# A change to a kernel

A Trainium2 kernel in raw Bass. Each change is traced through the code before it is run; then its result is given, and at the end why.

## The inputs

From the reference program:

~~~python
kernel_name = 'mk_gnn_preln_d2_gnn_r8_3ab9ff'
~~~

The reference program's inputs, by name, type and shape:

~~~text
x: float32 [12500, 64]
src: int32 [400000]
dst: int32 [400000]
edge_attr_64: float32 [400000, 64]
edge_weight: float32 [400000]
L0_gnn_W: float32 [64, 64]
L0_gnn_b: float32 [64]
L1_gnn_global_attr: float32 [512, 64]
L1_gnn_W1: float32 [192, 64]
L1_gnn_b1: float32 [64]
L1_gnn_W2: float32 [64, 64]
L1_gnn_b2: float32 [64]
L1_gnn_W3: float32 [64, 64]
L1_gnn_b3: float32 [64]
L1_gnn_g1: float32 [64]
L1_gnn_bt1: float32 [64]
L1_gnn_g2: float32 [64]
L1_gnn_bt2: float32 [64]
L1_gnn_g3: float32 [64]
L1_gnn_bt3: float32 [64]
~~~

## The kernel

This version passes the check below. Parts that the changes do not touch are left out, as marked.

~~~python
import concourse.bass as bass
from concourse import mybir
from contextlib import ExitStack
N = 12500
E = 400000
D = 64
P = 128
B = -(-N // P)
LAST = N - (B - 1) * P
NPAD = B * P
T = 25
CH = P * T
C = E // CH
G = 5
GT = T // G
TG = 16
GG = 4
GTG = TG // GG
EG = C * P * TG
TA = 18
NT = (E - EG) // P
NB = -(-NT // TA)
TL = NT - (NB - 1) * TA
SPAN = 7
TF = NT // C
W = D + 1
K = GT
R = NPAD + P
NG = 7
GB = B // NG
GC = GB * D
GP = GB // 2
COLS = B // 2 * P
BAD = P - LAST
HALF = GC // 2
KEY = SPAN * B
KH = KEY // 2
RA = TA * SPAN
OUTSIDE = 16384.0
EPS = 1e-5
assert C * CH == E and C % 2 == 1 and B % (2 * NG) == 0 and T % K == 0
assert NT * P == E - EG and TF * C == NT and 2 * TL == TA and RA <= P and NB == (C + 1) // 2
def gnn_kernel(nc, x, src, dst, ea, ew, w0, b0, gattr, w1, b1, w2, b2, w3, b3, g1, bt1, g2, bt2, g3, bt3, out):
    f32, bf16, i32 = mybir.dt.float32, mybir.dt.bfloat16, mybir.dt.int32
    ALU, ACT, AX = mybir.AluOpType, mybir.ActivationFunctionType, mybir.AxisListType
# ... lines 46 to 56 left out
    h_tab = nc.dram_tensor("h_tab", [P, B * D], f32).ap()
    h_rows = h_tab.rearrange("p (b d) -> (p b) d", d=D)
    sum_tab = nc.dram_tensor("sum_tab", [K * R, W], f32).ap()
    span_d = nc.dram_tensor("span_d", [C, 4], i32).ap()
    base_d = nc.dram_tensor("base_d", [C, 2], f32).ap()
    ctx = ExitStack()
    with ctx:
        def sb(name, shape, dt=f32):
            return ctx.enter_context(nc.sbuf_tensor(name, shape, dt))
        def sem(name):
            return ctx.enter_context(nc.semaphore(name))
        big = sb("big", [P, B * D + 10 * GC])
        X = big[:, 0:B * D]
# ... lines 70 to 72 left out
        TD, TW, TGD = T * D, T * W, TG * D
        ea_s = rows_sb[:, 0:2 * TD].rearrange("p (q n) -> p q n", q=2)
        ust = rows_sb[:, 2 * TD:2 * TD + 2 * TW].rearrange("p (q n) -> p q n", q=2)
        gat = rows_sb[:, 2 * TD + 2 * TW:2 * TD + 2 * TW + 2 * TGD].rearrange("p (q n) -> p q n", q=2)
        tg = rows_sb[:, :].rearrange("p (q k n) -> p q k n", q=2, k=K)
        H = Rl
        src_i = sb("src_i", [P, 2, T], i32)
        dst_i = sb("dst_i", [P, 2, TG], i32)
        gsrc_i = sb("gsrc_i", [P, 2, TG], i32)
        ew_s = sb("ew_s", [P, 2, TG])
        gidx = sb("gidx", [P, 2, TG], i32)
        sidx = sb("sidx", [P, 2, T], i32)
        hi_i = sb("hi_i", [P, T], i32)
        lo_i = sb("lo_i", [P, T], i32)
        hi_f = sb("hi_f", [P, T])
        lo_f = sb("lo_f", [P, T])
        src_f = sb("src_f", [P, T])
        row_f = sb("row_f", [P, T])
        flag = sb("flag", [P, T])
        parts = sb("parts", [P, P], bf16)
        partsT = sb("partsT", [2 * T, P], bf16)
        pw_s = sb("pw_s", [P, T])
        Mt = sb("Mt", [P, 2, GT * P], bf16)
        drel = sb("drel", [P, TG])
        ghi_i = sb("ghi_i", [P, TG], i32)
        glo_i = sb("glo_i", [P, TG], i32)
        ghi_f = sb("ghi_f", [P, TG])
        glo_f = sb("glo_f", [P, TG])
        St = sb("St", [P, GG, GTG * P], bf16)
        ea_p = sb("ea_p", [P, 3, T, W], bf16)
        msg_p = sb("msg_p", [P, TG, 3, D], bf16)
        wsum = sb("wsum", [P, D])
        iota_i = sb("iota_i", [P, P], i32)
        iota_f = sb("iota_f", [P, P])
        iota_b = sb("iota_b", [P, P], bf16)
        mod_i = sb("mod_i", [P, P], i32)
        mod_f = sb("mod_f", [P, P])
        pid_i = sb("pid_i", [P, 1], i32)
        pid_f = sb("pid_f", [P, 1])
        pmod_i = sb("pmod_i", [P, 1], i32)
        pmod_f = sb("pmod_f", [P, 1])
        kmod = sb("kmod", [P, 1])
        spare_row = sb("spare_row", [P, 1])
        ident = sb("ident", [P, P])
        ident_b = sb("ident_b", [P, P], bf16)
        fold = sb("fold", [P, P])
        before = sb("before", [P, P])
        sel_i = rows_sb[0:2 * T, 2 * TD:2 * TD + T * P].bitcast(i32)
        sel = sb("sel", [2 * T, T * P], bf16)
        pw_i = sb("pw_i", [P, 1], i32)
        pw_b = sb("pw_b", [P, 1], i32)
        pw_h = sb("pw_h", [P, 1], bf16)
        pw_f = pw_b[:, :].bitcast(f32)
        thr = sb("thr", [P, 1])
        dst_all = rows_sb[0:C, 2 * TD + 2 * TW:2 * TD + 2 * TW + P * TG].bitcast(i32)
        mm_i = sb("mm_i", [P, 2], i32)
        mm_f = sb("mm_f", [P, 1])
        mm_s = sb("mm_s", [P, 2], i32)
        span_f = sb("span_f", [P, 4])
        span_i = sb("span_i", [P, 4], i32)
        base_f = sb("base_f", [P, 2])
        spans = sb("spans", [1, C * 4], i32)
        bases = sb("bases", [P, 2 * C])
        Wd = sb("Wd", [P, 5, P])
        w1c = sb("w1c", [D, P])
        gcol = sb("gcol", [D, 1])
        brow = sb("brow", [P, D])
        vecs = sb("vecs", [P, 9])
        Ws = sb("Ws", [P, P])
        node_sb = big[:, B * D:B * D + 10 * GC]
        pairs_sb = node_sb[:, 0:8 * GC].rearrange("p (k q n) -> p k q n", k=4, q=2)
        hg, xc, sq, hT = pairs_sb[:, 0], pairs_sb[:, 1], pairs_sb[:, 2], pairs_sb[:, 3]
        ve = node_sb[:, 9 * GC:10 * GC]
        A = big[:, 0:TA * KEY]
        A_rows = A.rearrange("p (r h) -> p r h", h=B)
        dst_rest = node_sb[0:NB, 10 * GC - TA * P:10 * GC].bitcast(i32)
        Sf = node_sb[:, 0:TF * P]
        arow_i = sb("arow_i", [TA, 3, P], i32)
        ahl_i = sb("ahl_i", [TA, 2, P], i32)
        arow = sb("arow", [TA, 3, P])
        abase_i = sb("abase_i", [TA, 1], i32)
        abase = sb("abase", [TA, 1])
        acol = sb("acol", [P, 3 * TA])
        aw_b = sb("aw_b", [P, 3, TA], bf16)
        aw_f = sb("aw_f", [P, 3, TA])
        khot = sb("khot", [P, 2, KEY], bf16)
        wlo = sb("wlo", [P, 2, 3, P], bf16)
        iota_k = sb("iota_k", [P, KEY], mybir.dt.float16)
        rown = sb("rown", [P, 1])
        rown2 = sb("rown2", [P, 1])
        roh = sb("roh", [P, 2 * P])
        M_sb = sb("M_sb", [P, D])
        tile_of = sb("tile_of", [TA, RA])
        slot_of = sb("slot_of", [P, 1])
        outs = sb("outs", [P, 2])
        tmm_i = sb("tmm_i", [NB, 2, TA], i32)
        tmm_f = sb("tmm_f", [NB, 2, TA])
        bmm_i = sb("bmm_i", [NB, 2], i32)
        bmm_s = sb("bmm_s", [NB, 2], i32)
        bmm_f = sb("bmm_f", [NB, 2])
        badf = sb("badf", [NB, 3])
        ones = sb("ones", [NB, P])
        nf_f = sb("nf_f", [1, 1])
        nf_i = sb("nf_i", [1, 1], i32)
        tio_i = arow_i
        iotak_i = node_sb[:, 0:KEY].bitcast(i32)
        slot_i = node_sb[:, KEY:KEY + RA].bitcast(i32)
        slot_f = node_sb[:, 2 * KEY:2 * KEY + RA]
        slot_m = node_sb[:, 3 * KEY:3 * KEY + RA]
        ln_s = sb("ln_s", [P, GB])
        ln_m = sb("ln_m", [P, GB])
        ln_v = sb("ln_v", [P, 2, GB])
        ln_r = sb("ln_r", [P, 2, GB])
        ln_q = sb("ln_q", [P, GB])
        eps_t = sb("eps_t", [P, 1])
        rc = sb("rc", [P, GB])
        tsum = sb("tsum", [P, GB * W])
        st = sb("st", [P, 16])
        bias = sb("bias", [P, 3])
        PS = ctx.enter_context(nc.psum_tensor("PS", [P, 8 * 512], f32))
        def bank(n, width, parts_n=P):
            return PS[0:parts_n, n * 512:n * 512 + width]
        bc_ps = [bank(0, GT * P), bank(2, GT * P)]
        u_ps = [bank(4, GT * W), bank(5, GT * W)]
        pw_ps = [PS[:, n * 512 + GT * W:n * 512 + GT * W + GT] for n in (4, 5)]
        win_ps = bank(6, 3 * D)
        A_ps = [bank(0, KH), bank(2, KH)]
        M_ps = bank(7, D, RA)
        aw_ps = PS[:, 7 * 512 + P:7 * 512 + 2 * P]
        aT_ps = PS[:, 6 * 512 + 384:6 * 512 + 384 + 3 * TA]
        ab_ps = PS[0:RA, 6 * 512 + 440:6 * 512 + 441]
        f_ps = bank(6, D)
        ptT_ps = PS[:, 6 * 512 + 444:6 * 512 + 508].bitcast(bf16)
        T_ps = [PS[:, j * 128:(j + 1) * 128] for j in range(GP)]
        T_all = PS[:, 0:GC]
        V_ps = [PS[:, 1024 + j * 128:1024 + (j + 1) * 128] for j in range(GP)]
        V_all = PS[:, 1024:1024 + GC]
        Z_ps = [bank(4, HALF), bank(5, HALF)]
        small_ps = bank(6, 8)
        s_in = sem("inputs_loaded")
        s_w = sem("weights_loaded")
        s_da = sem("dst_loaded")
        s_zero = sem("zeros_ready")
        s_iota = sem("iotas_ready")
        s_const = sem("constants_ready")
        s_sp = sem("spans_in_sbuf")
        s_spo = sem("spans_stored")
        s_spl = sem("spans_loaded")
        s_nw = sem("window_counts_ready")
        s_cum = sem("windows_summed")
        s_xc = sem("centred")
        s_sq = sem("squared")
        s_var = sem("variance_ready")
        s_std = sem("deviation_ready")
        s_h = sem("h_ready")
        s_hTp = sem("h_transposed")
        s_hTs = sem("h_transposed_in_sbuf")
        s_Hp = sem("h_table_product")
        s_Hs = sem("h_table_rows_in_sbuf")
        s_Ho = [sem("h_table_stored_even"), sem("h_table_stored_odd")]
        s_ldA = [sem("edges_loaded_even"), sem("edges_loaded_odd")]
        s_ldB = [sem("dst_weights_loaded_even"), sem("dst_weights_loaded_odd")]
        s_parts = sem("src_parts_ready")
        s_pT = sem("src_parts_transposed")
        s_pTs = sem("src_parts_transposed_in_sbuf")
        s_gidx = sem("gather_rows_ready")
        s_er = sem("edge_parts_rounded")
        s_ed = sem("edge_rests_ready")
        s_mr = sem("message_parts_rounded")
        s_md = sem("message_rests_ready")
        s_bc = sem("src_broadcast")
        s_M = sem("masks_ready")
        s_U = sem("duplicates_summed")
        s_Us = sem("sums_in_sbuf")
        s_sidx = sem("scatter_rows_ready")
        s_pace = sem("pool_passed_a_wait")
        s_free = sem("scatter_slots_free")
        s_g = [sem("gathered_even"), sem("gathered_odd")]
        s_tab = [sem(f"table_{k}_added") for k in range(K)]
        s_S = sem("window_one_hots_ready")
        s_Sm = sem("window_product")
        s_acc = sem("window_taken")
        s_win = sem("chunk_windows_done")
        s_al = sem("batch_loaded")
        s_ak = sem("batch_keys_ready")
        s_at = sem("batch_transposed")
        s_kh = sem("key_one_hots_ready")
        s_ap = sem("tile_weights_product")
        s_ke = sem("tile_weights_in_sbuf")
        s_Hd = sem("batch_rows_product")
        s_Ms = sem("batch_rows_in_sbuf")
        s_ro = sem("row_one_hots_ready")
        s_aw = sem("batch_product")
        s_fok = sem("extra_buffers_free")
        s_fl = sem("extra_edges_loaded")
        s_fg = sem("extra_gather_rows_ready")
        s_fd = sem("extra_gathered")
        s_fs = sem("extra_one_hots_ready")
        s_fm = sem("extra_product")
        s_rest = sem("first_pass_done")
        s_tg = [sem("table_group_loaded_even"), sem("table_group_loaded_odd")]
        s_v = sem("mean_edges_ready")
        s_vTp = sem("mean_edges_transposed")
        s_vTs = sem("mean_edges_transposed_in_sbuf")
        s_z = sem("layer_product")
        s_r = sem("layer_activated")
        s_sum = sem("layer_summed")
        s_tot = sem("layer_total")
        s_mean = sem("layer_mean")
        s_dev = sem("layer_deviations")
        s_vp = sem("layer_deviations_summed")
        s_vt = sem("layer_variance_total")
        s_vs = sem("layer_variance")
        s_sd = sem("layer_std")
        s_bn = sem("norm_ready")
        s_bp = sem("next_bias_product")
        s_wr = sem("next_weights_ready")
        s_b1 = sem("first_bias_ready")
        s_y = sem("normed_ready")
        s_yT = sem("normed_transposed")
        s_o = sem("out_rows_ready")
        s_out = [sem("out_stored_even"), sem("out_stored_odd")]
        block = ctx.enter_context(nc.Block())
        @block.sync
        def _(sp):
            def load_edges(c, q):
                rows = ds(c * P, P)
                sp.dma_start(src_i[:, q, :], src_v[rows, :]).then_inc(s_ldA[q], 16)
                sp.dma_start(gsrc_i[:, q, :], gsrc_v[rows, :]).then_inc(s_ldA[q], 16)
                sp.dma_start(ea_s[:, q, :], ea_v[rows, :]).then_inc(s_ldA[q], 16)
            def load_dst(c, q):
                rows = ds(c * P, P)
                sp.dma_start(dst_i[:, q, :], dst_v[rows, :]).then_inc(s_ldB[q], 16)
                sp.dma_start(ew_s[:, q, :], ew_v[rows, :]).then_inc(s_ldB[q], 16)
            load_edges(0, 0)
            load_edges(1, 1)
            sp.wait_ge(s_zero, 1)
            def load_x():
                sp.dma_start(X[:, 0:(B - 1) * D].rearrange("p (b d) -> p b d", d=D),
                             x[0:(B - 1) * P, :].rearrange("(b p) d -> p b d", p=P)).then_inc(s_in, 16)
                sp.dma_start(X[0:LAST, (B - 1) * D:B * D], x[(B - 1) * P:N, :]).then_inc(s_in, 16)
            load_x()
            for n, w in enumerate((w0, w1[0:D, :], w1[D:2 * D, :], w2, w3)):
                for o in (0, D):
                    sp.dma_start(Wd[o:o + D, n, o:o + D], w).then_inc(s_w, 16)
            with nc.allow_non_contiguous_dma(reason="columns of 64 values"):
                for n, v in enumerate((b1, b2, b3, g1, g2, g3, bt1, bt2, bt3)):
                    for o in (0, D):
                        sp.dma_start(vecs[o:o + D, n:n + 1], v.rearrange("(d o) -> d o", o=1)).then_inc(s_w, 16)
                sp.dma_start(gcol[:, :], gattr[0:1, :].rearrange("o d -> d o")).then_inc(s_w, 16)
            for o in (0, D):
                sp.dma_start(w1c[:, o:o + D], w1[2 * D:3 * D, :]).then_inc(s_w, 16)
            sp.dma_start(brow[:, :], b0.rearrange("(o d) -> o d", o=1).broadcast_to([P, D])).then_inc(s_w, 16)
            sp.dma_start(dst_all, dst_chunks).then_inc(s_da, 16)
            sp.dma_start(dst_rest[0:NB - 1, :], dst_batches).then_inc(s_da, 16)
            for h in range(2):
                sp.dma_start(dst_rest[NB - 1:NB, h * TL * P:(h + 1) * TL * P], dst_last).then_inc(s_da, 16)
            load_dst(0, 0)
            def load_batch(b):
                sp.wait_ge(s_ak, b + 1)
                for n in range(3):
                    sp.dma_start(arow_i[:, n, :], rest[n].bitcast(i32)[ds(b * TA, TA), :] if n == 2 else rest[n][ds(b * TA, TA), :]).then_inc(s_al, 16)
            load_batch(0)
            for i in range(NG):
                sp.wait_ge(s_Hs, i + 2)
                sp.dma_start(h_tab[:, i * GC:(i + 1) * GC], H[:, i * GC:(i + 1) * GC]).then_inc(s_Ho[i % 2], 16)
            sp.wait_ge(s_sp, 1)
            sp.dma_start(span_d, span_i[0:C, :]).then_inc(s_spo, 16)
            sp.dma_start(base_d, base_f[0:C, :]).then_inc(s_spo, 16)
            sp.wait_ge(s_spo, 32)
            sp.dma_start(spans[:, :], span_d.rearrange("(o c) f -> o (c f)", o=1)).then_inc(s_spl, 16)
            with nc.allow_non_contiguous_dma(reason="one row for all partitions"):
                sp.dma_start(bases[:, :], base_d.rearrange("(o c) f -> o (c f)", o=1).broadcast_to([P, 2 * C])).then_inc(s_spl, 16)
            def load_next(c, q):
                sp.wait_ge(s_sidx, c - 1)
                load_edges(c, q)
                sp.wait_ge(s_win, c)
                load_dst(c - 1, 1 - q)
            with sp.Fori(0, (C - 3) // 2) as i:
                load_next(2 * i + 2, 0)
                load_batch(i + 1)
# ... lines 354 to 356 left out
            for n in range(3):
                for h in range(2):
                    last = rest[n][(NB - 1) * TA:NT, :]
                    sp.dma_start(arow_i[h * TL:(h + 1) * TL, n, :], last.bitcast(i32) if n == 2 else last).then_inc(s_al, 16)
            sp.wait_ge(s_win, C)
            load_dst(C - 1, 0)
# ... lines 363 to 374 left out
            def load_tables(i, q):
                for k in range(K):
                    sp.dma_start(tg[:, q, k, :], tabs[:, k, ds(i * GB * W, GB * W)]).then_inc(s_tg[q], 16)
# ... lines 378 to 397 left out
        def _(pool):
# ... lines 399 to 401 left out
            nc.gpsimd.iota(sel_i, pattern=[[1, T], [0, P]], base=0, channel_multiplier=0).then_inc(s_iota, 1)
            nc.gpsimd.iota(tio_i[:, 0, 0:RA].rearrange("p (t d) -> p t d", d=SPAN), pattern=[[1, TA], [0, SPAN]], base=0, channel_multiplier=0)
            nc.gpsimd.iota(slot_i[:, :], pattern=[[0, TA], [1, SPAN]], base=0, channel_multiplier=0)
            nc.gpsimd.iota(iotak_i[:, :], pattern=[[1, KEY]], base=0, channel_multiplier=0).then_inc(s_iota, 1)
# ... lines 406 to 412 left out
                for t in range(T):
                    k, g = t % K, t // K
                    pool.wait_ge(s_tab[k], 16 * (G * c + g) + 16)
                    pool.sem_inc(s_pace, 1)
                    pool.indirect_dma_start(
                        out=sum_tab, out_offset=bass.IndirectOffsetOnAxis(ap=sidx[:, q, t:t + 1], axis=0),
                        in_=ust[:, q, t * W:(t + 1) * W], in_offset=None,
                        element_offset=k * R * W, compute_op=ALU.add).then_inc(s_tab[k], 16)
                    if t == K - 1 and not first:
                        pool.sem_inc(s_free, 1)
            def gather(c, q):
                pool.wait_ge(s_gidx, c + 1)
                pool.wait_ge(s_win, c + 1)
                pool.sem_inc(s_pace, 1)
                for t in range(TG):
                    pool.indirect_dma_start(
                        out=gat[:, q, t * D:(t + 1) * D], out_offset=None, in_=h_rows,
                        in_offset=bass.IndirectOffsetOnAxis(ap=gidx[:, q, t:t + 1], axis=0)).then_inc(s_g[q], 16)
            scatter(0, 0, first=True)
            scatter(1, 1)
            pool.wait_ge(s_nw, 1)
            pool.wait_ge(s_Ho[0], 16 * 4)
            pool.wait_ge(s_Ho[1], 16 * 3)
            gather(0, 0)
            gather(1, 1)
            with pool.Fori(0, (C - 3) // 2) as i:
                gather(2 * i + 2, 0)
                scatter(2 * i + 2, 0)
                gather(2 * i + 3, 1)
                scatter(2 * i + 3, 1)
            gather(C - 1, 0)
            scatter(C - 1, 0)
            extra = pool.value_load(nf_i[0:1, 0:1], min_val=0, max_val=C)
            with pool.If(extra > 0), pool.Fori(0, extra) as i:
                pool.wait_ge(s_fg, i + 1)
                pool.sem_inc(s_pace, 1)
                for t in range(TF):
                    pool.indirect_dma_start(
                        out=gat[:, 0, t * D:(t + 1) * D], out_offset=None, in_=h_rows,
                        in_offset=bass.IndirectOffsetOnAxis(ap=gidx[:, 0, t:t + 1], axis=0)).then_inc(s_fd, 16)
        @block.scalar
        def _(act):
            act.wait_ge(s_const, 1)
            def round_messages(c, q, k):
                act.wait_ge(s_md, 3 * c + k + 1)
                nc.scalar.copy(msg_p[:, :, k, :], gat[:, q, :].rearrange("p (t d) -> p t d", d=D)).then_inc(s_mr, 1)
            def stage(c, q, loads, messages=None):
                act.wait_ge(s_ldA[q], loads)
                for k in range(3):
                    if k:
                        act.wait_ge(s_ed, 2 * c + k)
                    nc.scalar.copy(ea_p[:, k, :, 0:D], ea_s[:, q, :].rearrange("p (t d) -> p t d", d=D)).then_inc(s_er, 1)
                act.wait_ge(s_free, c + 1)
                for g in range(G):
                    b = (q + g) % 2
                    if messages and g % 2 == 0:
                        round_messages(*messages, g // 2)
                    act.wait_ge(s_U, G * c + g + 3)
                    nc.scalar.copy(ust[:, q, g * GT * W:(g + 1) * GT * W], u_ps[b])
                    nc.scalar.copy(pw_s[:, g * GT:(g + 1) * GT], pw_ps[b]).then_inc(s_Us, 1)
            def square(n, q):
                act.wait_ge(s_xc, n + 1)
                nc.scalar.activation(sq[:, q, :], xc[:, q, :], ACT.Square).then_inc(s_sq, 1)
            def deviation(n, q):
                act.wait_ge(s_var, n + 1)
                nc.scalar.activation(ln_r[:, q, :], ln_v[:, q, :], ACT.Sqrt, bias=eps_t[:, :], scale=1.0 / D).then_inc(s_std, 1)
            def transposed_h(n):
                act.wait_ge(s_hTp, n + 1)
                nc.scalar.copy(hT[:, 0, :], T_all).then_inc(s_hTs, 1)
            def table_step(i, q):
                square(i + 1, 1 - q)
                deviation(i, q)
                transposed_h(i)
            stage(0, 0, 48)
            stage(1, 1, 48)
            square(0, 0)
            with act.Fori(0, (NG - 1) // 2) as i:
                table_step(2 * i, 0)
                table_step(2 * i + 1, 1)
            deviation(NG - 1, 0)
            transposed_h(NG - 1)
            def tile_weights(b, messages=None):
                for k in range(TA):
                    if messages and k % 3 == 0 and k < 9:
                        round_messages(*messages, k // 3)
                    for h in range(2):
                        act.wait_ge(s_ap, 2 * (TA * b + k) + h + 5)
                        nc.scalar.copy(A[:, k * KEY + h * KH:k * KEY + (h + 1) * KH], A_ps[h]).then_inc(s_ke, 1)
            def batch_rows(b):
                act.wait_ge(s_Hd, b + 1)
                nc.scalar.copy(M_sb[0:RA, :], M_ps).then_inc(s_Ms, 1)
            tile_weights(0, (0, 0))
            with act.Fori(0, (C - 3) // 2) as i:
                stage(2 * i + 2, 0, 48 * i + 96, (2 * i + 1, 1))
                stage(2 * i + 3, 1, 48 * i + 96)
                batch_rows(i)
                tile_weights(i + 1, (2 * i + 2, 0))
            stage(C - 1, 0, 48 * ((C + 1) // 2), (C - 2, 1))
            batch_rows(NB - 2)
            tile_weights(NB - 1)
            batch_rows(NB - 1)
            for k in range(3):
                round_messages(C - 1, 0, k)
            act.wait_ge(s_b1, 1)
            def first_layer(i):
                transposed_h(i + NG)
                act.wait_ge(s_vTp, i + 2)
                nc.scalar.copy(hT[:, 1, :], V_all).then_inc(s_vTs, 1)
                for h in range(2):
                    act.wait_ge(s_z, 2 * i + h + 1)
                    nc.scalar.activation(Rl[:, ds(i * GC + h * HALF, HALF)], Z_ps[h], ACT.Relu,
                                         bias=bias[:, 0:1]).then_inc(s_r, 1)
            square(NG, 0)
            with act.Fori(0, (NG - 1) // 2) as i:
                for q in range(2):
                    square(2 * i + q + NG + 1, 1 - q)
                    deviation(2 * i + q + NG, q)
                    first_layer(2 * i + q)
            deviation(2 * NG - 1, 0)
            first_layer(NG - 1)
            for n in range(3):
                if n:
                    act.wait_ge(s_wr, n)
                    with act.Fori(0, NG) as i:
                        for h in range(2):
                            act.wait_ge(s_z, 2 * NG * n + 2 * i + h + 1)
                            nc.scalar.activation(Rl[:, ds(i * GC + h * HALF, HALF)], Z_ps[h], ACT.Relu,
                                                 bias=bias[:, n:n + 1]).then_inc(s_r, 1)
                act.wait_ge(s_mean, n + 1)
                nc.scalar.activation(acc[:, 0:COLS - BAD], Rl[:, 0:COLS - BAD], ACT.Square, bias=st[:, 2:3],
                                     accum_out=st[:, 3:4])
                nc.scalar.activation(acc[0:D, COLS - BAD:COLS], Rl[0:D, COLS - BAD:COLS], ACT.Square,
                                     bias=st[0:D, 2:3], accum_out=st[0:D, 4:5]).then_inc(s_dev, 1)
                act.wait_ge(s_vs, n + 1)
                nc.scalar.activation(st[:, 7:8], st[:, 6:7], ACT.Sqrt, bias=eps_t[:, :], scale=1.0 / N).then_inc(s_sd, 1)
        @block.vector
        def _(dve):
            V = nc.vector
            def fence():
                V.drain()
            def by_block(a):
                return a.rearrange("p (b d) -> p b d", d=D)
            V.memset(acc[:, :], 0.0)
            V.memset(X[:, (B - 1) * D:B * D], 0.0)
            V.memset(Wd[:, :, :], 0.0)
            V.memset(ea_p[:, :, :, D:W], 0.0)
            fence()
            V.memset(ea_p[:, 0, :, D:W], 1.0)
            V.memset(st[:, :], 0.0)
            V.memset(base_f[:, :], 0.0)
            V.memset(parts[:, :], 0.0)
            V.memset(eps_t[:, :], EPS)
            V.drain().then_inc(s_zero, 1)
            V.memset(ones[:, :], 1.0)
            dve.wait_ge(s_iota, 2)
            V.tensor_copy(iota_f[:, :], iota_i[:, :])
            V.tensor_copy(iota_b[:, :], iota_i[:, :])
            V.tensor_copy(pid_f[:, :], pid_i[:, :])
            V.tensor_single_scalar(mod_i[:, :], iota_i[:, :], D - 1, ALU.bitwise_and)
            V.tensor_single_scalar(pmod_i[:, :], pid_i[:, :], D - 1, ALU.bitwise_and)
            V.tensor_single_scalar(pw_b[:, :], pw_i[:, :], 23, ALU.logical_shift_left)
            fence()
            V.tensor_copy(mod_f[:, :], mod_i[:, :])
            V.tensor_copy(pmod_f[:, :], pmod_i[:, :])
            V.tensor_scalar(kmod[:, :], pid_f[:, :], float(T), -float(T), ALU.is_ge, ALU.mult)
            V.tensor_scalar(spare_row[:, :], pid_f[:, :], float(NPAD), None, ALU.add)
            V.tensor_scalar(thr[:, :], pw_f, 2.5, None, ALU.mult)
            V.tensor_copy(pw_h[:, :], pw_f)
            V.tensor_scalar(ident[:, :], iota_f[:, :], pid_f[:, :], None, ALU.is_equal)
            V.tensor_scalar(ident_b[:, :], iota_f[:, :], pid_f[:, :], None, ALU.is_equal)
            V.tensor_scalar(before[:, :], iota_f[:, :], pid_f[:, :], None, ALU.is_gt)
            fence()
            V.tensor_tensor(kmod[:, :], kmod[:, :], pid_f[:, :], ALU.add)
            V.tensor_scalar(fold[:, :], mod_f[:, :], pmod_f[:, :], None, ALU.is_equal)
            fence()
            V.tensor_copy(iota_k[:, :], iotak_i)
            V.tensor_scalar(tile_of[:, :], tio_i[:, 0, 0:RA], pid_f[0:TA, :], None, ALU.is_equal)
            V.tensor_copy(slot_f, slot_i)
            V.tensor_scalar(slot_m, iota_f[:, 0:RA], pid_f[:, :], None, ALU.is_equal)
            V.tensor_scalar(outs[:, 1:2], pid_f[:, :], float(TL), OUTSIDE, ALU.is_ge, ALU.mult)
            fence()
# ... lines 594 to 612 left out
            def centre(i, q, second=False):
                xg = X[:, ds(i * GC, GC)]
                if second:
                    V.tensor_tensor(xg, xg, acc[:, ds(i * GC, GC)], ALU.add)
                    fence()
                V.tensor_reduce(ln_s[:, :], by_block(xg), AX.X, ALU.add)
                fence()
                V.tensor_scalar(ln_m[:, :], ln_s[:, :], 1.0 / D, None, ALU.mult)
                fence()
                V.tensor_tensor(by_block(xc[:, q, :]), by_block(xg), ln_m[:, :].unsqueeze(2).broadcast_to([P, GB, D]),
                                ALU.subtract).then_inc(s_xc, 1)
            def normalise(n, q):
                dve.wait_ge(s_sq, n + 1)
                V.tensor_reduce(ln_v[:, q, :], by_block(sq[:, q, :]), AX.X, ALU.add).then_inc(s_var, 1)
                dve.wait_ge(s_std, n + 1)
                V.reciprocal(ln_q[:, :], ln_r[:, q, :])
                fence()
                V.scalar_tensor_tensor(out=by_block(hg[:, q, :]), in0=by_block(xc[:, q, :]), scalar=0.0,
                                       in1=ln_q[:, :].unsqueeze(2).broadcast_to([P, GB, D]),
                                       op0=ALU.max, op1=ALU.mult).then_inc(s_h, 1)
            def table_rows(i):
                dve.wait_ge(s_Hp, i + 1)
                V.tensor_tensor(by_block(H[:, i * GC:(i + 1) * GC]), by_block(V_all),
                                brow[:, :].unsqueeze(1).broadcast_to([P, GB, D]), ALU.add).then_inc(s_Hs, 1)
# ... lines 637 to 649 left out
            def gather_rows(q, n, ready):
                V.tensor_single_scalar(ghi_i[:, 0:n], gsrc_i[:, q, 0:n], 7, ALU.arith_shift_right)
                V.tensor_single_scalar(glo_i[:, 0:n], gsrc_i[:, q, 0:n], P - 1, ALU.bitwise_and)
                fence()
                V.tensor_copy(ghi_f[:, 0:n], ghi_i[:, 0:n])
                V.tensor_copy(glo_f[:, 0:n], glo_i[:, 0:n])
                fence()
                V.scalar_tensor_tensor(out=gidx[:, q, 0:n], in0=glo_f[:, 0:n], scalar=float(B), in1=ghi_f[:, 0:n],
                                       op0=ALU.mult, op1=ALU.add).then_inc(ready, 1)
# ... lines 659 to 778 left out
            def batch(b, out_col=0, loads=None, message_args=None, before=None):
# ... lines 780 to 795 left out
                V.tensor_copy(acol[:, :], aT_ps)
                V.tensor_tensor(rown[0:RA, :], ab_ps, slot_of[0:RA, :], ALU.add)
                fence()
                w = acol[:, 2 * TA:3 * TA]
                V.tensor_scalar(rown[0:RA, :], rown[0:RA, :], bases[0:RA, ds(2 * b + 1, 1)], None, ALU.subtract)
                V.tensor_copy(aw_b[:, 0, :], w)
                fence()
                V.tensor_copy(aw_f[:, 0, :], aw_b[:, 0, :])
                V.tensor_scalar(rown2[0:RA, :], rown[0:RA, :], float(P), None, ALU.subtract)
                fence()
                V.tensor_tensor(w, w, aw_f[:, 0, :], ALU.subtract)
# ... lines 807 to 813 left out
                for k in range(TA):
# ... lines 815 to 818 left out
                    for n in range(3):
                        last = V.tensor_scalar(wlo[:, k % 2, n, :], iota_b[:, :], acol[:, TA + k:TA + k + 1],
                                               aw_f[:, n, k:k + 1], ALU.is_equal, ALU.mult)
                    last.then_inc(s_kh, 1)
                    if k == 1:
                        if before is not None:
                            add_batch(before)
                        V.tensor_scalar(roh[0:RA, 0:P], iota_f[0:RA, :], rown[0:RA, :], None, ALU.is_equal)
                        V.tensor_scalar(roh[0:RA, P:2 * P], iota_f[0:RA, :], rown2[0:RA, :], None, ALU.is_equal).then_inc(s_ro, 1)
            def add_batch(b):
                block = dve.value_load(spans[0:1, ds(4 * b + 3, 1)], min_val=0, max_val=B - 2)
                dve.wait_ge(s_aw, b + 1)
                a = acc[:, ds(block * D, 2 * D)]
                V.tensor_tensor(a, a, aw_ps, ALU.add)
                fence()
# ... lines 834 to 887 left out
            dve.wait_ge(s_in, 64)
            centre(0, 0, second=True)
            with dve.Fori(0, (NG - 1) // 2) as i:
                for q in range(2):
                    n = 2 * i + q
                    centre(n + 1, 1 - q, second=True)
                    dve.wait_ge(s_hTp, NG + n - 1)
                    normalise(NG + n, q)
# ... lines 896 to 930 left out
        @block.tensor
        def _(pe):
            mm = nc.tensor.matmul
            pe.wait_ge(s_const, 1)
            def transpose_h(q):
                for j in range(GP):
                    last = nc.tensor.transpose(T_ps[j], hg[:, q, j * P:(j + 1) * P], ident[:, :])
                return last
            def table_product(i, q):
                pe.wait_ge(s_h, i + 1)
                transpose_h(q).then_inc(s_hTp, 1)
                pe.wait_ge(s_hTs, i + 1)
                pe.wait_ge(s_Hs, i + 1)
                for j in range(GP):
                    last = mm(V_ps[j], hT[:, 0, j * P:(j + 1) * P], Wd[:, 0, :], start=True, stop=True)
                last.then_inc(s_Hp, 1)
            def broadcast(c, q, g):
                b = (q + g) % 2
                pe.wait_ge(s_M, G * c + g + 1)
                for j in range(GT):
                    t = g * GT + j
                    last = mm(bc_ps[b][:, j * P:(j + 1) * P], sel[:, t * P:(t + 1) * P], partsT[:, :], start=True, stop=True)
                last.then_inc(s_bc, 1)
            def prepare(c, q, rows=None):
                pe.wait_ge(s_parts, c + 1)
                nc.tensor.transpose(ptT_ps, parts[:, :], ident_b[:, :]).then_inc(s_pT, 1)
                pe.wait_ge(s_pTs, c + 1)
                broadcast(c, q, 0)
                broadcast(c, q, 1)
                for g in range(G):
                    b = (q + g) % 2
                    n = G * c + g
                    pe.wait_ge(s_M, n + 3)
                    pe.wait_ge(s_Us, n + 1)
                    if g == 0:
                        pe.wait_ge(s_er, 3 * c + 3)
                    for j in range(GT):
                        t = g * GT + j
                        mask = Mt[:, b, j * P:(j + 1) * P]
                        for k in range(3):
                            mm(u_ps[b][:, j * W:(j + 1) * W], mask, ea_p[:, k, t, :], start=(k == 0), stop=(k == 2))
                        last = mm(pw_ps[b][:, j:j + 1], mask, pw_h[:, :], start=True, stop=True)
                    last.then_inc(s_U, 1)
                    if g + 2 < G:
                        broadcast(c, q, g + 2)
                    if rows:
                        batch_rows(rows[0], *rows[1 + g:3 + g])
            def windows(c, q):
                count = pe.value_load(spans[0:1, ds(4 * c + 1, 1)], min_val=1, max_val=B)
                pe.wait_ge(s_mr, 3 * c + 3)
                done = pe.value_load(spans[0:1, ds(4 * c + 2, 1)], min_val=0, max_val=B * C)
                with pe.Fori(0, count) as j:
                    pe.wait_ge(s_acc, done + j + 1)
                    for g in range(GG):
                        pe.wait_ge(s_S, (done + j) * GG + g + 1)
                        for t in range(GTG):
                            e = g * GTG + t
                            last = mm(win_ps, St[:, g, t * P:(t + 1) * P], msg_p[:, e, :, :],
                                      start=(e == 0), stop=(e == TG - 1))
                        last.then_inc(s_Sm, 1)
            prepare(0, 0)
            prepare(1, 1)
            pe.wait_ge(s_w, 16 * 32)
            with pe.Fori(0, (NG - 1) // 2) as i:
                table_product(2 * i, 0)
                table_product(2 * i + 1, 1)
            table_product(NG - 1, 0)
            pe.wait_ge(s_nw, 1)
            mm(small_ps[0:C, 0:1], before[0:C, 0:C], span_f[0:C, 1:2], start=True, stop=True)
            mm(small_ps[:, 6:7], ones[:, :], badf[:, 2:3], start=True, stop=True)
            mm(small_ps[:, 1:2], w1c[:, :], gcol[:, :], start=True, stop=True).then_inc(s_cum, 1)
            pe.wait_ge(s_spl, 32)
            def batch(b, before=None):
                pe.wait_ge(s_ak, b + 2)
                mm(ab_ps, tile_of[:, :], abase[:, :], start=True, stop=True)
                for n in range(3):
                    last = nc.tensor.transpose(aT_ps[:, n * TA:(n + 1) * TA], arow[:, n, :], ident[0:TA, 0:TA])
                last.then_inc(s_at, 1)
                if before is not None:
                    batch_rows(before, cuts[1][-1], B)
                    batch_sum(before)
                for k in range(TA):
                    pe.wait_ge(s_kh, TA * b + k + 1)
                    for h in range(2):
                        pe.wait_ge(s_ke, 2 * (TA * b + k) + h + 1)
                        for n in range(3):
                            last = mm(A_ps[h], wlo[:, k % 2, n, :], khot[:, k % 2, h * KH:(h + 1) * KH], start=(n == 0), stop=(n == 2))
                        last.then_inc(s_ap, 1)
            def batch_rows(b, h0, h1):
                for h in range(h0, h1):
                    last = mm(M_ps, A_rows[:, :, h], H[:, h * D:(h + 1) * D], start=(h == 0), stop=(h == B - 1))
                if h1 == B:
                    last.then_inc(s_Hd, 1)
            def batch_sum(b):
                pe.wait_ge(s_ro, b + 1)
                pe.wait_ge(s_Ms, b + 1)
                mm(aw_ps[:, 0:D], roh[0:RA, 0:P], M_sb[0:RA, :], start=True, stop=True)
                mm(aw_ps[:, D:2 * D], roh[0:RA, P:2 * P], M_sb[0:RA, :], start=True, stop=True).then_inc(s_aw, 1)
            cuts = [[0, 16, 43, 44, 45, 46, 47, 48], [48, 55, 82, 83, 84, 85, 86, 87]]
            def step(b, c, q, half):
                n = cuts[half]
                batch_rows(b, n[0], n[1])
                windows(c, q)
                batch_rows(b, n[1], n[2])
                prepare(c + 2, q, [b] + n[2:])
            batch(0)
            with pe.Fori(0, (C - 3) // 2) as i:
                pe.wait_ge(s_ke, 2 * TA * (i + 1) + 2)
                step(i, 2 * i, 0, 0)
                step(i, 2 * i + 1, 1, 1)
                batch(i + 1, i)
            pe.wait_ge(s_ke, 2 * TA * (NB - 1) + 2)
            step(NB - 2, C - 3, 0, 0)
            batch_rows(NB - 2, cuts[1][0], B)
            batch_sum(NB - 2)
            windows(C - 2, 1)
            batch(NB - 1)
            pe.wait_ge(s_ke, 2 * TA * NB + 2)
            batch_rows(NB - 1, 0, B)
            batch_sum(NB - 1)
            windows(C - 1, 0)
            extra = pe.value_load(nf_i[0:1, 0:1], min_val=0, max_val=C)
            with pe.If(extra > 0), pe.Fori(0, extra) as i:
                with pe.Fori(0, B) as j:
                    pe.wait_ge(s_fs, i * B + j + 1)
                    for t in range(TF):
                        last = mm(f_ps, Sf[:, t * P:(t + 1) * P], gat[:, 0, t * D:(t + 1) * D], start=(t == 0), stop=(t == TF - 1))
                    last.then_inc(s_fm, 1)
            def first_layer(i, q):
                pe.wait_ge(s_h, NG + i + 1)
                transpose_h(q).then_inc(s_hTp, 1)
                pe.wait_ge(s_v, i + 1)
                for j in range(GP):
                    last = nc.tensor.transpose(V_ps[j], ve[:, j * P:(j + 1) * P], ident[:, :])
                last.then_inc(s_vTp, 1)
                pe.wait_ge(s_hTs, NG + i + 1)
                pe.wait_ge(s_vTs, i + 1)
                for h in range(2):
                    cols = slice(h * HALF, (h + 1) * HALF)
                    mm(Z_ps[h], Wd[:, 1, :], hT[:, 0, cols], start=True, stop=False)
                    mm(Z_ps[h], Wd[:, 2, :], hT[:, 1, cols], start=False, stop=True).then_inc(s_z, 1)
            with pe.Fori(0, (NG - 1) // 2) as i:
                first_layer(2 * i, 0)
                first_layer(2 * i + 1, 1)
            first_layer(NG - 1, 0)
            for n in range(3):
                if n:
                    pe.wait_ge(s_wr, n)
                    with pe.Fori(0, NG) as i:
                        for h in range(2):
                            pe.wait_ge(s_r, 2 * NG * n + 2 * i + h - 1)
                            mm(Z_ps[h], Ws[:, :], Rl[:, ds(i * GC + h * HALF, HALF)], start=True, stop=True).then_inc(s_z, 1)
                pe.wait_ge(s_sum, n + 1)
                mm(small_ps[:, 2:3], fold[:, :], st[:, 0:1], start=True, stop=True).then_inc(s_tot, 1)
                pe.wait_ge(s_vp, n + 1)
                mm(small_ps[:, 3:4], fold[:, :], st[:, 5:6], start=True, stop=True).then_inc(s_vt, 1)
                if n < 2:
                    pe.wait_ge(s_bn, n + 1)
                    mm(small_ps[:, 4:5], Wd[:, 3 + n, :], st[:, 11:12], start=True, stop=True).then_inc(s_bp, 1)
            for i in range(NG):
                pe.wait_ge(s_y, i + 1)
                transpose_h(i % 2).then_inc(s_yT, 1)
_INS = ["x", "src", "dst", "edge_attr_64", "edge_weight", "L0_gnn_W", "L0_gnn_b", "L1_gnn_global_attr",
        "L1_gnn_W1", "L1_gnn_b1", "L1_gnn_W2", "L1_gnn_b2", "L1_gnn_W3", "L1_gnn_b3",
        "L1_gnn_g1", "L1_gnn_bt1", "L1_gnn_g2", "L1_gnn_bt2", "L1_gnn_g3", "L1_gnn_bt3"]
def kernel(**inputs):
    import numpy as np
    import concourse.bacc as bacc
    from concourse.bass_utils import run_bass_kernel_spmd
    nc = bacc.Bacc("TRN2", target_bir_lowering=False, num_devices=1)
    arrays, args = {}, []
    for name in _INS:
        a = np.ascontiguousarray(inputs[name])
        arrays[f"in_{name}"] = a
        args.append(nc.dram_tensor(f"in_{name}", a.shape, mybir.dt.from_np(a.dtype), kind="ExternalInput").ap())
    out = nc.dram_tensor("out_0", (N, D), mybir.dt.float32, kind="ExternalOutput").ap()
    gnn_kernel(nc, *args, out)
    r = run_bass_kernel_spmd(nc, [arrays], core_ids=[0])
    return r.results[0]["out_0"]
~~~

## The check

Each version is built for the chip and then run in the instruction-level simulator with its race detector on. The run must end, and the outputs must be finite and agree with the reference within bounds. A version can fail by a data race, a semaphore race, a deadlock, NaN or inf, wrong values, a read of memory that it has not written, or a refusal by the build. The simulator fills memory that was never written with NaN and refuses most reads of bytes that still belong to an earlier tile. The race detector takes semaphore waits and drains, with what follows from them, as order. Queue order serves between TensorE's matmuls and transposes, except in the row-tile case below; on another engine it does not order a compute instruction's write after an earlier compute instruction's read, whatever the distance. It also counts as data races, when nothing orders them, two engines on one PSUM bank and 32-partition quadrant, reads included; two matmuls from different row tiles of one tiling mode into one bank and quadrant; and two Pool instructions in which different Q7 cores both read or both write the same 16 partitions, the cores being counted from each operand's start partition. A wait on an engine's compute instruction covers its earlier compute instructions. Most reads of SBUF or PSUM bytes last written under another tensor's name are refused, padding included.

## Change 1, to the kernel above

~~~diff
--- before.py
+++ after.py
@@ -162,6 +162,7 @@
         rown2 = sb("rown2", [P, 1])
         roh = sb("roh", [P, 2 * P])
         M_sb = sb("M_sb", [P, D])
+        MT_sb = sb("MT_sb", [D, RA])
         tile_of = sb("tile_of", [TA, RA])
         slot_of = sb("slot_of", [P, 1])
         outs = sb("outs", [P, 2])
@@ -197,7 +198,8 @@
         pw_ps = [PS[:, n * 512 + GT * W:n * 512 + GT * W + GT] for n in (4, 5)]
         win_ps = bank(6, 3 * D)
         A_ps = [bank(0, KH), bank(2, KH)]
-        M_ps = bank(7, D, RA)
+        MT_ps = bank(7, RA, D)
+        M_ps = PS[0:RA, 7 * 512 + 320:7 * 512 + 384]
         aw_ps = PS[:, 7 * 512 + P:7 * 512 + 2 * P]
         aT_ps = PS[:, 6 * 512 + 384:6 * 512 + 384 + 3 * TA]
         ab_ps = PS[0:RA, 6 * 512 + 440:6 * 512 + 441]
@@ -260,6 +262,8 @@
         s_ap = sem("tile_weights_product")
         s_ke = sem("tile_weights_in_sbuf")
         s_Hd = sem("batch_rows_product")
+        s_MT = sem("batch_columns_in_sbuf")
+        s_Mp = sem("batch_columns_turned")
         s_Ms = sem("batch_rows_in_sbuf")
         s_ro = sem("row_one_hots_ready")
         s_aw = sem("batch_product")
@@ -500,6 +504,8 @@
                         nc.scalar.copy(A[:, k * KEY + h * KH:k * KEY + (h + 1) * KH], A_ps[h]).then_inc(s_ke, 1)
             def batch_rows(b):
                 act.wait_ge(s_Hd, b + 1)
+                nc.scalar.copy(MT_sb[:, :], MT_ps).then_inc(s_MT, 1)
+                act.wait_ge(s_Mp, b + 1)
                 nc.scalar.copy(M_sb[0:RA, :], M_ps).then_inc(s_Ms, 1)
             tile_weights(0, (0, 0))
             with act.Fori(0, (C - 3) // 2) as i:
@@ -1018,10 +1024,12 @@
                         last.then_inc(s_ap, 1)
             def batch_rows(b, h0, h1):
                 for h in range(h0, h1):
-                    last = mm(M_ps, A_rows[:, :, h], H[:, h * D:(h + 1) * D], start=(h == 0), stop=(h == B - 1))
+                    last = mm(MT_ps, H[:, h * D:(h + 1) * D], A_rows[:, :, h], start=(h == 0), stop=(h == B - 1))
                 if h1 == B:
                     last.then_inc(s_Hd, 1)
             def batch_sum(b):
+                pe.wait_ge(s_MT, b + 1)
+                mm(M_ps, MT_sb[:, :], ident[0:D, 0:D], start=True, stop=True).then_inc(s_Mp, 1)
                 pe.wait_ge(s_ro, b + 1)
                 pe.wait_ge(s_Ms, b + 1)
                 mm(aw_ps[:, 0:D], roh[0:RA, 0:P], M_sb[0:RA, :], start=True, stop=True)
~~~

### Trace

1. The hunks in order.
 - New SBUF tensor `MT_sb` [64, 126] fp32, 504 B per partition.
 - `MT_ps` is bank 7, partitions 0-63, columns 0-125. `M_ps` moves to bank 7, partitions 0-125, columns 320-383.
 - New semaphores `s_MT` and `s_Mp`.
 - ScalarE `batch_rows` copies `MT_ps` to `MT_sb` (inc `s_MT`), waits `s_Mp`, then copies `M_ps` to `M_sb` (inc `s_Ms`).
 - TensorE `batch_rows` swaps its operands and accumulates into `MT_ps`.
 - `batch_sum` waits `s_MT`, multiplies `MT_sb` by an identity into `M_ps`, and increments `s_Mp`.

2. Space. The visible tensors sum to about 120,870 B. `acc`, `Rl` and `rows_sb` are declared in lines left out. Their printed uses need 25,088, 25,088 and 36,400 B. That gives 207,442 B, and 207,946 B with `MT_sb`, against about 208 KiB. Rounding each tensor up adds perhaps 1.5 KB. The growth fits on these figures.

3. Shapes. NB = 63, RA = 126, B = 98, and TA*KEY = 12348 = 126*98. `mm(MT_ps, H[:, h*D:(h+1)*D], A_rows[:, :, h])` has stationary [128, 64], moving [128, 126] with step 98, and output [64, 126]. It computes the sum over p of H[p, hD+d]*A[p, r, h], the transpose of the old product. Output width 126 stays in one bank. A strided moving SBUF operand is an ordinary access pattern. Both operands are fp32.

4. The turn. `mm(M_ps, MT_sb[:, :], ident[0:D, 0:D])` has K = 64, stationary [64, 126], moving [64, 64] and output [126, 64]. This is MT transposed, in the layout `M_sb[0:RA, :]` expects. A product with the identity adds only zeros. `ident` is built on VectorE, and TensorE starts behind `pe.wait_ge(s_const, 1)`. The `s_const` increment is in left-out lines, but `ident` already serves `transpose_h` and `arow` there.

5. Do starts in bank 7 break the long accumulation? For batch b up to 61, `start=(h == 0)` comes in `step`, and h = 97 comes in `batch_rows(before, 87, B)`, or on the tail in `batch_rows(..., B)`; for b = 62 both come in `batch_rows(NB - 1, 0, B)`. Between them TensorE writes `win_ps`, `ptT_ps`, `aT_ps` and `ab_ps` in bank 6, and `bc_ps`, `u_ps` and `pw_ps` in banks 0-5. None is bank 7. The starts of `M_ps` and `aw_ps` clear the bits of bank 7, but `MT_ps` is finished and already copied by then. The next batch begins with its own start. Clearing bits leaves data alone, so the second `aw_ps` start does not damage the first half.

6. Columns: `MT_ps` 0-125, `aw_ps` 128-255, `M_ps` 320-383. They are disjoint. Width 126 would have met `M_ps` at its old columns 0-63, hence the move.

7. Bank conflict, TensorE against ScalarE. After `s_Hd` = b+1 the next TensorE instruction touching bank 7 is the turn, behind `pe.wait_ge(s_MT, b + 1)`, so the first copy is complete. The second copy starts after `s_Mp` = b+1. The next write is `aw_ps`, behind `pe.wait_ge(s_Ms, b + 1)`. Both closed.

8. Bank conflict with VectorE. `add_batch(b)` reads `aw_ps` after `s_aw`. In the loop it runs at k == 1 of batch b+1. TensorE's k = 2 waits for the `s_kh` value issued after it, and only then reaches the next step's h = 0 write. That order holds for `MT_ps` too. On the tail, after `batch_sum(NB-2)`, `batch(NB-1)` passes the same `s_kh` waits before `batch_rows(NB-1, 0, B)`. The VectorE call passing `before` is left out; nothing in the diff changes it. ScalarE reads bank 7 only after `s_Hd`, later than this.

9. Row tiles. The turn has K = 64 from partition 0, its neighbours K = 128 or 126. Can they overlap in bank 7? Before the turn, `s_MT` implies the last `MT_ps` matmul completed. After it, `s_Ms` implies the turn completed. They are ordered by semaphores, not only by the queue.

10. SBUF reuse. `MT_sb` for batch b+1 is written after `s_Hd` = b+2, set by a TensorE instruction after batch b's turn. `M_sb` is rewritten after `s_Mp` = b+2, later than the `aw_ps` matmuls of b. `A` is overwritten by `tile_weights(b+1)` after the `s_Hd` wait, so the final read as moving operand is over.

11. Deadlock trace. b = 0: ScalarE runs stages 2 and 3, then waits `s_Hd` 1. TensorE does both steps, the `batch(1, 0)` transposes, and rows 87-97, giving `s_Hd` 1. Copy gives `s_MT` 1, turn gives `s_Mp` 1, copy gives `s_Ms` 1. Middle b = 30 uses 31 throughout. b = 61 follows `stage(C - 1)`, whose `prepare` is already issued by `step(NB - 2, C - 3)`. b = 62 follows `tile_weights(62)`, and all three counts end at 63. The new wait on ScalarE needs only the turn, which precedes the `s_ro` wait, so VectorE enters no new cycle. Each semaphore has one incrementer.

12. Weighing. No fault emerges. The riskiest new access is the turn's write into bank 7 beside ScalarE's read of `MT_ps`; `pe.wait_ge(s_MT, b + 1)` closes it. The residual risk is in lines left out. The forecast is a pass.

Verdict before the run: it passes the check (chance of passing: 94 in 100).

### Result

The version passed the check. It also gave the right result on a Trainium2 chip.

## Why change 1 passed

A near version failed with a data race:

~~~text
PsumBankConflict: PSUM bank conflict (core 0): PE WRITE(PS) and the earlier DVE READ(PS) both use PSUM bank 6, partitions 0-31, and nothing orders them: the earlier instruction is DVE instruction #351 and engine PE is only synchronized with DVE instructions through #349.
Prior Instruction I-3022 : DVE TensorTensor out=[dt.float32@rown_set:[[1, 126], [1, 1]]] in=[dt.float32@PS_set+3512:[[4096, 126], [1, 1]], dt.float32@slot_of_set:[[1, 126], [1, 1]]] op=AluOpType.add 
[cut]
~~~

From that version to this one:

~~~diff
--- before.py
+++ after.py
@@ -200,5 +200,5 @@
         A_ps = [bank(0, KH), bank(2, KH)]
         MT_ps = bank(7, RA, D)
-        M_ps = PS[0:RA, 6 * 512 + 256:6 * 512 + 320]
+        M_ps = PS[0:RA, 7 * 512 + 320:7 * 512 + 384]
         aw_ps = PS[:, 7 * 512 + P:7 * 512 + 2 * P]
         aT_ps = PS[:, 6 * 512 + 384:6 * 512 + 384 + 3 * TA]
~~~

The easiest place to break is the new extra product, `mm(M_ps, MT_sb[:, :], ident[0:D, 0:D])`. In `batch(b, before)`, TensorE issues it soon after the `s_at` increment. `s_at` releases VectorE to read `ab_ps` and `aT_ps` in bank 6, and between that increment and this write TensorE waits only for ScalarE's `s_MT`, which does not cover those VectorE reads.

With `M_ps` at `6 * 512 + 256`, the turn met exactly that read. The message names the TensorTensor with out `rown`, from PS offset 3512 = 6*512+440, which is `ab_ps`. Disjoint columns did not help. By the check's rule, and the Trainium skill's PSUM page, the unit is bank × quadrant.

At `7 * 512 + 320` the turn shares bank 7 only with `MT_ps` and `aw_ps`:
- ScalarE's copies are fenced by `s_MT`, `s_Mp` and `s_Ms`.
- In the loop, VectorE's `aw_ps` read stands in `add_batch`, at k == 1. TensorE must pass `pe.wait_ge(s_kh, TA * b + k + 1)` for k = 2 before the next `MT_ps` or `M_ps` write.

The next TensorE write to bank 6 also comes after those `s_kh` waits, behind VectorE's `rown` read.

The trace in hindsight. The forecast was right. Steps 7 and 8 decided it: ScalarE is fenced by `s_MT` and `s_Ms`, VectorE's `aw_ps` read by `s_kh`. The trace did not ask why bank 6 would be unsafe for `M_ps`; the near version answers that.

Step 2 is false in "That gives 207,442 B": 120,870 + 25,088 + 25,088 + 36,400 is 207,446, hence 207,950 with `MT_sb`. The space still fits.

Step 2's sizes for `acc`, `Rl` and `rows_sb` are inferred from their uses, because the declarations are left out. Step 4's `s_const` order and step 8's tail, where the `add_batch` call is unseen, also rested on left-out lines. The simulator's pass settles those doubts for the simulator, and the chip gave the right result.

To carry over. When a change adds a TensorE write to a PSUM bank, list every other engine's earlier read or write of that bank and quadrant, whatever the columns, and find a wait before the write that covers each; a bank whose readers are released just before the write is unsafe without such a wait.
